# A change to a kernel

A Trainium2 kernel in raw Bass. Each change is traced through the code before it is run; then its result is given, and at the end why.

## The inputs

From the reference program:

~~~python
kernel_name = 'mk_adj_preln_d2_adj_r2_ce2e62'
_drawn_inputs = setup_inputs
def setup_inputs(seed: int=0):
    np.random.seed(seed)
    _w = jnp.asarray
    def _rec_inputs():
        import jax
        import jax.numpy as jnp
        _gk = jax.random.key(seed)
        x = -0.0005207 + 1.001 * jax.random.normal(jax.random.fold_in(_gk, 1), (4096, 128), jnp.float32)
        _w = (1.0 + jnp.arange(4096, dtype=jnp.float32)) ** (-0.5)
        _w = _w / _w.mean()
        _pij = jnp.clip(0.00195312 * _w[:, None] * _w[None, :], 0.0, 1.0)
        _a = jax.random.uniform(jax.random.fold_in(_gk, 2), (4096, 4096)) < _pij
        _a = jnp.logical_or(_a, jnp.eye(4096, dtype=bool))
        _af = _a.astype(jnp.float32)
        _af = _af * jax.random.uniform(jax.random.fold_in(_gk, 3), (4096, 4096), jnp.float32, 0.05, 1)
        adj = _af
        return (x, adj)
    x, adj = _rec_inputs()
    def _L0_gnn_setup():
        import jax, jax.numpy as jnp
        import numpy as np
        N = 8192
        IN_DIM = 128
        OUT_DIM = 128
        def _message(X, A, W):
            deg = jnp.sum(A, axis=1, keepdims=True)
            A_norm = A / jnp.where(deg > 0, deg, 1.0)
            return A_norm @ X @ W
        key = jax.random.key(seed)
        k1, k2, k3, k4 = jax.random.split(key, 4)
        X = jax.random.normal(k1, (N, IN_DIM), dtype=jnp.float32)
        A = jax.random.uniform(k2, (N, N), dtype=jnp.float32)
        W_in = jax.random.normal(k3, (IN_DIM, OUT_DIM), dtype=jnp.float32) / np.sqrt(IN_DIM)
        W_out = jax.random.normal(k4, (IN_DIM, OUT_DIM), dtype=jnp.float32) / np.sqrt(IN_DIM)
        return {'X': X, 'A': A, 'W_in': W_in, 'W_out': W_out}
    _L0_gnn_all = _L0_gnn_setup()
    _L0_gnn_in = {k: v for k, v in _L0_gnn_all.items() if k in ('W_in', 'W_out')}
    del _L0_gnn_all
    def _L1_gnn_setup():
        import jax, jax.numpy as jnp
        import numpy as np
        N = 8192
        U = 128
        AVG_DEGREE = 32
        key = jax.random.key(seed)
        kx, ka, kw = jax.random.split(key, 3)
        x = jax.random.normal(kx, (N, U), dtype=jnp.float32)
        adj = (jax.random.uniform(ka, (N, N)) < AVG_DEGREE / N).astype(jnp.float32)
        W = jax.random.normal(kw, (U, U), dtype=jnp.float32) * 0.05
        b = jnp.zeros((U,), dtype=jnp.float32)
        return {'x': x, 'adj': adj, 'W': W, 'b': b}
    _L1_gnn_all = _L1_gnn_setup()
    _L1_gnn_in = {k: v for k, v in _L1_gnn_all.items() if k in ('W', 'b')}
    del _L1_gnn_all
    return {'x': x, 'adj': adj, 'L0_gnn_W_in': _L0_gnn_in['W_in'], 'L0_gnn_W_out': _L0_gnn_in['W_out'], 'L1_gnn_W': _L1_gnn_in['W'], 'L1_gnn_b': _L1_gnn_in['b']}
def setup_inputs(seed=0):
    import zlib
    import numpy as np
    out = dict(_drawn_inputs(seed))
    spreads = {'L1_gnn_b': (0.0, 0.1)}
    factors = {}
    for name, (base, spread) in spreads.items():
        noise = np.random.default_rng([zlib.crc32(name.encode()), seed]).standard_normal(out[name].shape)
        drawn = base * np.exp(spread * noise) if base else spread * noise
        out[name] = jnp.asarray(drawn.astype(out[name].dtype))
    for name, factor in factors.items():
        out[name] = (out[name] * factor).astype(out[name].dtype)
    return out
~~~

## The kernel

This version passes the check below.

~~~python
from contextlib import ExitStack
import concourse.bass as bass
from concourse import mybir
F32, F32R = mybir.dt.float32, mybir.dt.float32r
ACT = mybir.ActivationFunctionType
ALU = mybir.AluOpType
AX = mybir.AxisListType
N = 4096
D = 128
P = 128
NQ, R = 4, 32
SPAN = 1024
HALF = 512
ITERS = N // SPAN
NCX = SPAN // P
C = N // P
STRIPS = HALF // R
QCOLS = SPAN // NQ
PIECES = 2 * C // NCX
UPP = 4
UNITS = PIECES * UPP
PASS_UNITS = ITERS * UNITS
SLOTS = 4
TDEPTH = 4
SLOT_OF = (0, 2, 3, 1)
LEAD = 2
DVE_NORMS = (0, 4)
WHOLE = UNITS // 2
LOAD = 16 * NQ
EPS = 1e-5
def natural_blocks(u):
    return () if u < 3 else (2 * u - 6, 2 * u - 5) if u < 6 else (u,)
def rows_summed(u):
    return (u - 1,) * (u > 0) + (u,) * (u == UNITS - 1)
def gnn_kernel(nc, x, adj, w_in, w_out, w_sage, bias, out):
    ctx = ExitStack()
    with ctx:
        def sb(name, shape, dt=F32):
            return ctx.enter_context(nc.sbuf_tensor(name, shape, dt))
        def bank(name):
            return ctx.enter_context(nc.psum_tensor(name, [P, HALF], F32))
        def sem(name):
            return ctx.enter_context(nc.semaphore(name))
        raw = sb("raw", [P, SLOTS, STRIPS * QCOLS])
        turned = sb("turned", [P, TDEPTH, 2, HALF])
        high = sb("high", [P, 4, HALF], F32R)
        low = sb("low", [P, 4, HALF], F32R)
        h_full = sb("h_full", [P, C, D])
        h_high = sb("h_high", [P, C, D], F32R)
        h_low = sb("h_low", [P, C, D], F32R)
        y_full = sb("y_full", [P, C // 2, D])
        y_high = sb("y_high", [P, C // 2, D], F32R)
        y_low = sb("y_low", [P, C // 2, D], F32R)
        x2 = sb("x2", [P, C, D])
        p2 = sb("p2", [P, C, D])
        w_in_sb = sb("w_in_sb", [P, D])
        w_out_sb = sb("w_out_sb", [P, D])
        w_sage_sb = sb("w_sage_sb", [P, D])
        bias_low = sb("bias_low", [1, D], F32R)
        bias_parts = sb("bias_parts", [2, 4, D], F32R)
        ones = sb("ones", [2, P], F32R)
        row_part = sb("row_part", [P, ITERS * C])
        col_part = sb("col_part", [P, 2 * ITERS * C])
        stats = sb("stats", [P, NCX, 6])
        mean_var = sb("mean_var", [P, NCX, 2])
        var = sb("var", [P, 2, NCX])
        std = sb("std", [P, 2, NCX])
        inv_std = sb("inv_std", [P, 2, NCX])
        shift = sb("shift", [P, 2, NCX])
        deg = sb("deg", [P, 2, C])
        positive = sb("positive", [P, 2, C])
        inv_deg = sb("inv_deg", [P, 2, C])
        stage = y_full[:, :, :].rearrange("p (z c q) (t s) -> p z c (q t) s", z=2, c=NCX, t=4)
        nat_high = y_high[:, 0:NCX, :].rearrange("p c d -> p (c d)")
        discard = y_high[:, NCX:2 * NCX, :].rearrange("p c d -> p (c d)")
        nat_low = y_low[:, :, :].rearrange("p (two c) d -> p two (c d)", two=2)
        x_rows = [x2, raw[:, 1, :].rearrange("p (c d) -> p c d", d=D)]
        small = p2[:, :, :].rearrange("p (z b) d -> p z (b d)", b=4)
        bias_row = p2[0:1, 0:4, :]
        late_stage = small[:, 2:4, :].rearrange("p z x -> p (z x)").rearrange(
            "p (c q s) -> p c q s", c=NCX, q=NQ)
        half_sum = [bank("half_sum0"), bank("half_sum1")]
        panel_sum = [bank("panel_sum0"), bank("panel_sum1")]
        project = [bank("project0"), bank("project1")]
        x_in = [sem(f"x_in{k}") for k in range(C // NCX)]
        w_loaded = sem("w_loaded")
        ones_set = sem("ones_set")
        bias_high_ready = sem("bias_high_ready")
        bias_low_ready = sem("bias_low_ready")
        bias_ready = sem("bias_ready")
        nat_low_ready = sem("nat_low_ready")
        slot_in = [sem(f"slot_in{i}") for i in range(SLOTS)]
        unit_turned = sem("unit_turned")
        high_ready = sem("high_ready")
        low_ready = sem("low_ready")
        pool_low_ready = sem("pool_low_ready")
        unit_used = sem("unit_used")
        natural_used = sem("natural_used")
        row_summed = sem("row_summed")
        half_staged = sem("half_staged")
        panel_staged = sem("panel_staged")
        project_done = sem("project_done")
        project_read = sem("project_read")
        dve_step = sem("dve_step")
        var_ready = sem("var_ready")
        std_ready = sem("std_ready")
        scale_ready = sem("scale_ready")
        h_written = sem("h_written")
        deg_ready = sem("deg_ready")
        x_added = sem("x_added")
        x_scaled = sem("x_scaled")
        h_high_ready = sem("h_high_ready")
        h_ready = sem("h_ready")
        y_high_ready = sem("y_high_ready")
        y_ready = sem("y_ready")
        swish_ready = sem("swish_ready")
        sum_ready = sem("sum_ready")
        stored = sem("stored")
        block = ctx.enter_context(nc.Block())
        def turned_slot(unit):
            return unit % TDEPTH
        def split_free(ps, unit):
            return unit - 1 if ps == 0 else unit - 3
        def splits(ps, v, u):
            before = ps * PASS_UNITS + v * UNITS + u
            return before if ps == 0 or (ps == 1 and isinstance(v, int) and v == 0 and u < WHOLE) else before - WHOLE
        def splits_of_kind(ps, v, u):
            before = ps * (PASS_UNITS // 2) + v * (UNITS // 2) + u // 2
            return before if ps == 0 else before - WHOLE // 2
        def whole_unit(ps, v, u):
            return ps == 1 and isinstance(v, int) and v == 0 and u < WHOLE
        def wait_unless_none(eng, sem_, value):
            if not isinstance(value, int) or value > 0:
                eng.wait_ge(sem_, value)
        def load_x_spans(eng, at, spans):
            for k in spans:
                for q in range(NQ):
                    r0 = SPAN * k + QCOLS * q
                    eng.dma_start(x_rows[at][R * q:R * (q + 1), NCX * k:NCX * (k + 1), :],
                                  x[r0:r0 + QCOLS, :].rearrange("(c r) d -> r c d", r=R)).then_inc(x_in[k], 16)
        @block.sync
        def _(sp):
            def load_turned(e, v, slot):
                h, k = divmod(e, C // NCX)
                for q in range(NQ):
                    src = adj[bass.ds(v * SPAN + h * HALF, HALF), SPAN * k + QCOLS * q:SPAN * k + QCOLS * (q + 1)]
                    sp.dma_start(raw[R * q:R * (q + 1), slot, :].rearrange("p (g x) -> p g x", g=STRIPS),
                                 src.rearrange("(g s) x -> s g x", s=R)).then_inc(slot_in[slot], 16)
            def load_natural(e, v, slot):
                k, hh = divmod(e, 2)
                for q in (1, 2, 3, 0):
                    r0 = SPAN * k + QCOLS * q + P * hh
                    src = adj[r0:r0 + P, bass.ds(v * SPAN, SPAN)]
                    sp.dma_start(raw[R * q:R * (q + 1), slot, :].rearrange("p (j x) -> p j x", j=4),
                                 src.rearrange("(j r) x -> r j x", r=R)).then_inc(slot_in[slot], 16)
            def load_x(at, spans):
                load_x_spans(sp, at, spans)
            def pass0(v, first=None):
                for e in range(PIECES):
                    n = v * PIECES + e
                    if not isinstance(n, int) or n >= 2:
                        sp.wait_ge(unit_turned, (n - 1) * UPP)
                    load_turned(e, v, 2 * (e % 2))
                    if not isinstance(n, int) or n >= 2:
                        sp.wait_ge(natural_used, (n - 1) * 4)
                        sp.wait_ge(row_summed, (n - 1) * 4)
                    if first is not None and e < 2:
                        load_x(0, (2 + e,))
                    load_natural(e, v, 2 * (e % 2) + 1)
                    if first is not None and e == 0:
                        first()
            def store(v, g):
                sp.wait_ge(sum_ready, v * 2 + g + 1)
                for q in range(NQ):
                    sp.dma_start(out[bass.ds(v * SPAN + QCOLS * q + P * g, P), :].rearrange("(j r) d -> r j d", r=R),
                                 x2[R * q:R * (q + 1), bass.ds(v * NCX + 4 * g, 4), :]).then_inc(stored, 16)
            def later_pass(ps, v, stores):
                for e in range(PIECES):
                    if ps == 1 and isinstance(v, int) and v == 0 and e < SLOTS:
                        if e == 0:
                            sp.wait_ge(unit_turned, PASS_UNITS - UPP)
                        elif e == 1:
                            sp.wait_ge(natural_used, ITERS * C - 4)
                            sp.wait_ge(row_summed, ITERS * C - 4)
                            load_x(1, range(C // NCX))
                            sp.wait_ge(unit_turned, PASS_UNITS)
                        elif e == 2:
                            sp.wait_ge(natural_used, ITERS * C)
                            sp.wait_ge(row_summed, ITERS * C)
                        else:
                            sp.wait_ge(x_added, C)
                    else:
                        sp.wait_ge(unit_turned, ps * PASS_UNITS + v * UNITS + (e - 3) * UPP)
                    load_turned(e, v, SLOT_OF[e % SLOTS])
                    if stores and e == 6:
                        store(v - 1, 0)
                        store(v - 1, 1)
            def load_weights():
                for dst, src in ((w_in_sb, w_in), (w_out_sb, w_out), (w_sage_sb, w_sage)):
                    sp.dma_start(dst[:, :], src).then_inc(w_loaded, 16)
                for j in range(4):
                    sp.dma_start(bias_row[:, j, :], bias.rearrange("(a d) -> a d", a=1)).then_inc(w_loaded, 16)
            load_x(0, (0, 1))
            pass0(0, load_weights)
            with sp.Fori(1, ITERS) as v:
                pass0(v)
            for ps in (1, 2):
                later_pass(ps, 0, False)
                with sp.Fori(1, ITERS) as v:
                    later_pass(ps, v, ps == 2)
            store(ITERS - 1, 0)
            store(ITERS - 1, 1)
            sp.wait_ge(stored, 2 * ITERS * LOAD)
        @block.vector
        def _(dve):
            steps = [0]
            def step(ins):
                steps[0] += 1
                ins.then_inc(dve_step, 1)
            def settle():
                dve.wait_ge(dve_step, steps[0])
            def turn(ps, v, u):
                unit = ps * PASS_UNITS + v * UNITS + u
                e, w = divmod(u, UPP)
                if ps == 0:
                    slot, loads = 2 * (e % 2), v * (PIECES // 2) + e // 2 + 1
                else:
                    slot = SLOT_OF[e % SLOTS]
                    loads = ITERS * PIECES // 2 + ((ps - 1) * ITERS + v) * (PIECES // SLOTS) + e // SLOTS + 1
                if w == 0:
                    dve.wait_ge(slot_in[slot], loads * LOAD)
                wait_unless_none(dve, unit_used, unit - TDEPTH + 1)
                src = raw[:, slot, :].rearrange("p (g x) -> p g x", g=STRIPS)[:, :, 64 * w:64 * (w + 1)]
                dst = turned[:, turned_slot(u), :, :].rearrange("p c (g s) -> p g c s", s=R)
                nc.vector.transpose(dst, src).then_inc(unit_turned, 1)
            def split_low(ps, v, u):
                unit = ps * PASS_UNITS + v * UNITS + u
                dve.wait_ge(high_ready, splits(ps, v, u) + 1)
                wait_unless_none(dve, unit_used, split_free(ps, unit))
                t = turned[:, turned_slot(u), :, :]
                if ps == 0:
                    nc.vector.tensor_tensor(low[:, 0:2, :], t, high[:, 0:2, :].bitcast(F32),
                                            ALU.subtract).then_inc(low_ready, 1)
                else:
                    nc.vector.tensor_tensor(low[:, u % 4, :], t[:, 1, :], high[:, u % 4, :].bitcast(F32),
                                            ALU.subtract).then_inc(low_ready, 1)
            def stage_half(v, h):
                dve.wait_ge(unit_used, v * UNITS + (h + 1) * (UNITS // 2))
                if h == 0:
                    wait_unless_none(dve, project_done, v * 4)
                nc.vector.tensor_copy(stage[:, 0, :, 2 * h:2 * h + 2, :].rearrange("p c q s -> p q c s"),
                                      half_sum[h][:, :].rearrange("p (q c s) -> p q c s", q=2, s=R)
                                      ).then_inc(half_staged, 1)
            def stage_panel(v):
                dve.wait_ge(natural_used, (v + 1) * C)
                for h in range(2):
                    last = nc.vector.tensor_copy(stage[:, 1, :, 2 * h:2 * h + 2, :].rearrange("p c q s -> p q c s"),
                                                 panel_sum[h][:, :].rearrange("p (q c s) -> p q c s", q=2, s=R))
                    last.then_inc(panel_staged, 1)
            def keep_project(v, g):
                dve.wait_ge(project_done, v * 4 + g + 1)
                dst = (x2 if g < 2 else p2)[:, :, :].rearrange("p c d -> p (c d)")
                nc.vector.tensor_copy(dst[:, bass.ds(v * SPAN + (g % 2) * HALF, HALF)],
                                      project[g % 2][:, :]).then_inc(project_read, 1)
            def split_natural(v, b):
                dve.wait_ge(row_summed, v * C + b + 1)
                wait_unless_none(dve, natural_used, v * C + b - 3)
                slot, j = 2 * (b // 4 % 2) + 1, b % 4
                nc.vector.tensor_tensor(nat_low[:, b // 2 % 2, :], raw[:, slot, SPAN * j:SPAN * (j + 1)],
                                        nat_high.bitcast(F32), ALU.subtract).then_inc(nat_low_ready, 1)
            def turn_ahead(ps, v, u):
                turn(ps, *((v, u) if u < UNITS else (v + 1, u - UNITS)))
            def pass0(v, prev, hooks={}):
                for u in range(UNITS):
                    turn_ahead(0, v, u + LEAD)
                    if u % 2 == 0:
                        split_low(0, v, u)
                    elif u > 1:
                        split_natural(v, u - 2)
                    if prev is not None and u == 2:
                        stage_half(prev, 1)
                        stage_panel(prev)
                    if prev is not None and u in (6, 8):
                        for g in (0, 1):
                            keep_project(prev, u - 6 + g)
                    if u == 17:
                        stage_half(v, 0)
                    if u in hooks:
                        hooks[u]()
                split_natural(v, C - 1)
            def norm_scale(src, call):
                g, side = call % ITERS, call % 2
                for j in range(NCX):
                    step(nc.vector.bn_stats(stats[:, j, :], src[:, NCX * g + j, :]))
                settle()
                for j in range(NCX):
                    step(nc.vector.bn_aggr(mean_var[:, j, :], stats[:, j, :]))
                settle()
                if call >= 2:
                    dve.wait_ge(h_written, call - 1)
                nc.vector.tensor_scalar(var[:, side, :], mean_var[:, :, 1], EPS, None, ALU.add).then_inc(var_ready, 1)
                dve.wait_ge(std_ready, call + 1)
                step(nc.vector.reciprocal(inv_std[:, side, :], std[:, side, :]))
                settle()
                if call not in DVE_NORMS:
                    nc.vector.scalar_tensor_tensor(out=shift[:, side, :], in0=mean_var[:, :, 0], scalar=-1.0,
                                                   in1=inv_std[:, side, :], op0=ALU.mult, op1=ALU.mult
                                                   ).then_inc(scale_ready, 1)
                    return
                if call == ITERS:
                    dve.wait_ge(unit_used, PASS_UNITS)
                    dve.wait_ge(natural_used, ITERS * C)
                for j in range(NCX):
                    ins = nc.vector.tensor_scalar(h_full[:, NCX * g + j, :], src[:, NCX * g + j, :],
                                                  mean_var[:, j, 0:1], inv_std[:, side, j:j + 1],
                                                  ALU.subtract, ALU.mult)
                ins.then_inc(scale_ready, 1)
                dve.wait_ge(scale_ready, call + 1)
            def first_norm(g):
                dve.wait_ge(x_in[g], LOAD)
                norm_scale(x_rows[0], g)
            def second_norm(g):
                blocks = range(NCX * g, NCX * (g + 1))
                if g == 0:
                    dve.wait_ge(x_in[g], 2 * LOAD)
                    for c in blocks:
                        nc.vector.scalar_tensor_tensor(out=x2[:, c, :], in0=x2[:, c, :], scalar=inv_deg[:, 0, c:c + 1],
                                                       in1=x_rows[1][:, c, :], op0=ALU.mult, op1=ALU.add
                                                       ).then_inc(x_added, 1)
                dve.wait_ge(x_added, NCX * (g + 1))
                dve.wait_ge(project_read, 4 * (g + 1))
                for c in blocks:
                    step(nc.vector.scalar_tensor_tensor(out=x2[:, c, :], in0=p2[:, c, :], scalar=inv_deg[:, 1, c:c + 1],
                                                        in1=x2[:, c, :], op0=ALU.mult, op1=ALU.add))
                settle()
                norm_scale(x2, ITERS + g)
            def split_bias():
                dve.wait_ge(bias_high_ready, 1)
                nc.vector.tensor_tensor(bias_low[:, :], bias_row[:, 0, :], bias_parts[0:1, 0, :].bitcast(F32),
                                        ALU.subtract).then_inc(bias_low_ready, 1)
            nc.vector.memset(ones[:, :].bitcast(F32), 1.0).then_inc(ones_set, 1)
            first_norm(0)
            turn(0, 0, 0)
            turn(0, 0, 1)
            pass0(0, None, {1: lambda: first_norm(1), 4: lambda: first_norm(2), 8: lambda: first_norm(3),
                            12: split_bias})
            with dve.Fori(1, ITERS) as v:
                pass0(v, v - 1)
            dve.wait_ge(row_summed, ITERS * C)
            dve.wait_ge(high_ready, PASS_UNITS)
            step(nc.vector.tensor_reduce(deg[:, 0, :], row_part[:, :].rearrange("p (v c) -> p c v", c=C),
                                         AX.X, ALU.add))
            step(nc.vector.tensor_reduce(deg[:, 1, :], col_part[:, :].rearrange("p (v c) -> p c v", c=C),
                                         AX.X, ALU.add))
            settle()
            step(nc.vector.tensor_scalar(positive[:, :, :], deg[:, :, :], 0.0, None, ALU.is_gt))
            settle()
            step(nc.vector.tensor_tensor(deg[:, :, :], deg[:, :, :], positive[:, :, :], ALU.mult))
            settle()
            step(nc.vector.tensor_tensor(deg[:, :, :], deg[:, :, :], positive[:, :, :], ALU.subtract))
            settle()
            step(nc.vector.tensor_scalar(deg[:, :, :], deg[:, :, :], 1.0, None, ALU.add))
            settle()
            nc.vector.reciprocal(inv_deg[:, :, :], deg[:, :, :]).then_inc(deg_ready, 1)
            dve.wait_ge(deg_ready, 1)
            second_norm(0)
            turn(1, 0, 2)
            turn(1, 0, 3)
            second_norm(1)
            def keep_last(z):
                keep_project(ITERS - 1, 2 * z)
                keep_project(ITERS - 1, 2 * z + 1)
            def finish_y(v):
                for g in range(2):
                    dve.wait_ge(y_high_ready, v * 2 + g + 1)
                    nc.vector.tensor_tensor(y_low[:, bass.ds(v * 4 + 2 * g, 2), :],
                                            small[:, g, 0:2 * D].rearrange("p (c d) -> p c d", d=D),
                                            y_high[:, bass.ds(v * 4 + 2 * g, 2), :].bitcast(F32),
                                            ALU.subtract).then_inc(y_ready, 1)
            def finish_out(v):
                for g in range(2):
                    dve.wait_ge(swish_ready, v * 2 + g + 1)
                    place = x2[:, bass.ds(v * NCX + 4 * g, 4), :]
                    nc.vector.tensor_tensor(place, small[:, g, :].rearrange("p (c d) -> p c d", d=D), place,
                                            ALU.add).then_inc(sum_ready, 1)
            def later_pass(ps, v, finish, turned_before=LEAD, hooks={}, last=False):
                for u in range(UNITS):
                    if u + LEAD >= turned_before and not (last and u + LEAD >= UNITS):
                        turn_ahead(ps, v, u + LEAD)
                    if u % 2 == 0 and not whole_unit(ps, v, u):
                        split_low(ps, v, u)
                    if finish is not None and u == 10:
                        finish()
                    if u in hooks:
                        hooks[u]()
            later_pass(1, 0, None, turned_before=4, hooks={
                3: lambda: keep_last(0), 4: lambda: second_norm(2), 5: lambda: keep_last(1),
                8: lambda: second_norm(3)})
            with dve.Fori(1, ITERS) as v:
                later_pass(1, v, lambda: finish_y(v - 1))
            later_pass(2, 0, lambda: finish_y(ITERS - 1))
            with dve.Fori(1, ITERS - 1) as v:
                later_pass(2, v, lambda: finish_out(v - 1))
            later_pass(2, ITERS - 1, lambda: finish_out(ITERS - 2), last=True)
            finish_out(ITERS - 1)
        @block.gpsimd
        def _(pool):
            def low_parts(ps, v, hooks={}):
                for u in range(1, UNITS, 2):
                    if u in hooks:
                        hooks[u]()
                    if whole_unit(ps, v, u):
                        continue
                    unit = ps * PASS_UNITS + v * UNITS + u
                    pool.wait_ge(high_ready, splits(ps, v, u) + 1)
                    wait_unless_none(pool, unit_used, split_free(ps, unit))
                    if ps == 0:
                        nc.gpsimd.tensor_tensor(low[:, 2:4, :], turned[:, turned_slot(u), :, :],
                                                high[:, 2:4, :].bitcast(F32), ALU.subtract).then_inc(pool_low_ready, 1)
                    else:
                        nc.gpsimd.tensor_tensor(low[:, u % 4, :], turned[:, turned_slot(u), 1, :],
                                                high[:, u % 4, :].bitcast(F32), ALU.subtract).then_inc(pool_low_ready, 1)
            def low_h(call):
                pool.wait_ge(h_high_ready, call + 1)
                group = slice(NCX * (call % ITERS), NCX * (call % ITERS + 1))
                nc.gpsimd.tensor_tensor(h_low[:, group, :], h_full[:, group, :], h_high[:, group, :].bitcast(F32),
                                        ALU.subtract).then_inc(h_ready, 1)
            def add_x(g):
                pool.wait_ge(x_in[g], 2 * LOAD)
                if g == ITERS - 1:
                    pool.wait_ge(project_read, 4 * ITERS - 2)
                for c in range(NCX * g, NCX * (g + 1)):
                    nc.gpsimd.tensor_scalar(x2[:, c, :], x2[:, c, :], inv_deg[:, 0, c:c + 1], 0.0,
                                            ALU.mult, ALU.add).then_inc(x_scaled, 1)
                pool.wait_ge(x_scaled, NCX * g)
                group = slice(NCX * g, NCX * (g + 1))
                nc.gpsimd.tensor_tensor(x2[:, group, :], x2[:, group, :], x_rows[1][:, group, :],
                                        ALU.add).then_inc(x_added, NCX)
            low_h(0)
            low_parts(0, 0, {3: lambda: low_h(1), 7: lambda: low_h(2), 11: lambda: low_h(3)})
            with pool.Fori(1, ITERS) as v:
                low_parts(0, v)
            pool.wait_ge(deg_ready, 1)
            for g in range(1, ITERS):
                pool.wait_ge(x_added, NCX)
                add_x(g)
                if g >= 2:
                    low_h(ITERS + g - 2)
            low_h(2 * ITERS - 2)
            low_h(2 * ITERS - 1)
            for ps in (1, 2):
                low_parts(ps, 0)
                with pool.Fori(1, ITERS) as v:
                    low_parts(ps, v)
        @block.scalar
        def _(act):
            def split_high(ps, v, u):
                if whole_unit(ps, v, u):
                    return
                unit = ps * PASS_UNITS + v * UNITS + u
                act.wait_ge(unit_turned, unit + 1)
                wait_unless_none(act, unit_used, split_free(ps, unit))
                t = turned[:, turned_slot(u), :, :]
                if ps == 0:
                    h, c = divmod(2 * u, C)
                    for j in range(2):
                        ins = nc.scalar.activation(
                            high[:, 2 * (u % 2) + j, :], t[:, j, :], ACT.Copy,
                            accum_out=col_part[:, bass.ds(v * 2 * C + h * C + c + j, 1)])
                    ins.then_inc(high_ready, 1)
                else:
                    nc.scalar.activation(high[:, u % 4, :], t[:, 1, :], ACT.Copy).then_inc(high_ready, 1)
            def sum_rows(v, b):
                e, j = divmod(b, 4)
                slot = 2 * (e % 2) + 1
                if j == 0:
                    act.wait_ge(slot_in[slot], (v * (PIECES // 2) + e // 2 + 1) * LOAD)
                if b % 2 == 0:
                    wait_unless_none(act, row_summed, v * C + b - 1)
                    out_ = discard
                else:
                    wait_unless_none(act, natural_used, v * C + b - 1)
                    out_ = nat_high
                nc.scalar.activation(out_, raw[:, slot, SPAN * j:SPAN * (j + 1)], ACT.Copy,
                                     accum_out=row_part[:, bass.ds(v * C + b, 1)]).then_inc(row_summed, 1)
            def write_h(call):
                g, side = call % ITERS, call % 2
                src = x_rows[0] if call < ITERS else x2
                act.wait_ge(var_ready, call + 1)
                nc.scalar.activation(std[:, side, :], var[:, side, :], ACT.Sqrt).then_inc(std_ready, 1)
                act.wait_ge(scale_ready, call + 1)
                group = slice(NCX * g, NCX * (g + 1))
                if call in DVE_NORMS:
                    nc.scalar.activation(h_full[:, group, :], h_full[:, group, :], ACT.Relu).then_inc(h_written, 1)
                else:
                    for j in range(NCX):
                        c = NCX * g + j
                        ins = nc.scalar.activation(h_full[:, c, :], src[:, c, :], ACT.Relu,
                                                   bias=shift[:, side, j:j + 1], scale=inv_std[:, side, j:j + 1])
                    ins.then_inc(h_written, 1)
                act.wait_ge(h_written, call + 1)
                nc.scalar.activation(h_high[:, group, :], h_full[:, group, :], ACT.Copy).then_inc(h_high_ready, 1)
            write_h(0)
            def pass0(v, hooks={}):
                for u in range(UNITS):
                    split_high(0, v, u)
                    if u in hooks:
                        hooks[u]()
                    for b in rows_summed(u):
                        sum_rows(v, b)
            def split_bias():
                act.wait_ge(w_loaded, 7 * 16)
                nc.scalar.activation(bias_parts[0:1, :, :], bias_row[:, :, :], ACT.Copy).then_inc(bias_high_ready, 1)
                act.wait_ge(bias_low_ready, 1)
                for j in range(4):
                    act.dma_start(bias_parts[1:2, j, :].bitcast(F32), bias_low[:, :].bitcast(F32)).then_inc(bias_ready, 16)
            pass0(0, {1: lambda: write_h(1), 4: lambda: write_h(2), 8: lambda: write_h(3), 12: split_bias})
            with act.Fori(1, ITERS) as v:
                pass0(v)
            write_h(ITERS)
            act.wait_ge(project_done, 4 * (ITERS - 1))
            act.wait_ge(unit_used, PASS_UNITS)
            nc.scalar.activation(stage[:, 0, :, 2:4, :].rearrange("p c q s -> p q c s"),
                                 half_sum[1][:, :].rearrange("p (q c s) -> p q c s", q=2, s=R),
                                 ACT.Copy).then_inc(half_staged, 1)
            act.wait_ge(natural_used, ITERS * C)
            for h in range(2):
                nc.scalar.activation(stage[:, 1, :, 2 * h:2 * h + 2, :].rearrange("p c q s -> p q c s"),
                                     panel_sum[h][:, :].rearrange("p (q c s) -> p q c s", q=2, s=R),
                                     ACT.Copy).then_inc(panel_staged, 1)
            for call in range(ITERS + 1, 2 * ITERS):
                write_h(call)
            def stage_half(ps, v, h):
                act.wait_ge(unit_used, (ps * ITERS + v) * UNITS + (h + 1) * (UNITS // 2))
                act.wait_ge(project_done, 4 * ITERS + ((ps - 1) * ITERS + v) * 2)
                nc.scalar.activation(late_stage[:, :, 2 * h:2 * h + 2, :].rearrange("p c q s -> p q c s"),
                                     half_sum[h][:, :].rearrange("p (q c s) -> p q c s", q=2, s=R),
                                     ACT.Copy).then_inc(half_staged, 1)
            def swish_y(v):
                for g in range(2):
                    act.wait_ge(project_done, 4 * ITERS + v * 2 + g + 1)
                    z = project[g][:, :].rearrange("p (b two d) -> p b two d", two=2, d=D)
                    nc.scalar.activation(y_full[:, bass.ds(v * 4 + 2 * g, 2), :], z[:, :, 0, :], ACT.Silu)
                    nc.scalar.activation(small[:, g, 0:2 * D].rearrange("p (c d) -> p c d", d=D), z[:, :, 1, :],
                                         ACT.Silu)
                    nc.scalar.activation(y_high[:, bass.ds(v * 4 + 2 * g, 2), :], z[:, :, 1, :],
                                         ACT.Silu).then_inc(y_high_ready, 1)
            def swish_out(v):
                for g in range(2):
                    act.wait_ge(project_done, 6 * ITERS + v * 2 + g + 1)
                    act.wait_ge(y_ready, 2 * ITERS)
                    nc.scalar.activation(small[:, g, :], project[g][:, :], ACT.Silu).then_inc(swish_ready, 1)
            def later_pass(ps, v, prev, swish):
                for u in range(UNITS):
                    split_high(ps, v, u)
                    if prev is not None and u == 3:
                        stage_half(prev[0], prev[1], 1)
                    if prev is not None and u == 8:
                        swish()
                    if u == 19:
                        stage_half(ps, v, 0)
            later_pass(1, 0, None, None)
            with act.Fori(1, ITERS) as v:
                later_pass(1, v, (1, v - 1), lambda: swish_y(v - 1))
            later_pass(2, 0, (1, ITERS - 1), lambda: swish_y(ITERS - 1))
            with act.Fori(1, ITERS) as v:
                later_pass(2, v, (2, v - 1), lambda: swish_out(v - 1))
            stage_half(2, ITERS - 1, 1)
            swish_out(ITERS - 1)
        @block.tensor
        def _(pe):
            def turned_unit(ps, v, u):
                unit = ps * PASS_UNITS + v * UNITS + u
                h, c = divmod(2 * u, C)
                if u % (UNITS // 2) == 0:
                    wait_unless_none(pe, half_staged, (ps * ITERS + v) * 2 + h - 1)
                acc = half_sum[h][:, :]
                if whole_unit(ps, v, u):
                    pe.wait_ge(unit_turned, unit + 1)
                    for j in range(2):
                        ins = nc.tensor.matmul(acc, h_full[:, c + j, :], turned[:, turned_slot(u), j, :],
                                               start=c + j == 0, stop=c + j == C - 1)
                    return ins
                pe.wait_ge(high_ready, splits(ps, v, u) + 1)
                pe.wait_ge((low_ready, pool_low_ready)[u % 2], splits_of_kind(ps, v, u) + 1)
                if ps > 0:
                    whole = h_full[:, c, :] if ps == 1 else y_full[:, c // 2, :]
                    nc.tensor.matmul(acc, whole, turned[:, turned_slot(u), 0, :], start=c == 0, stop=False)
                for j in range(2) if ps == 0 else (1,):
                    s = 2 * (u % 2) + j if ps == 0 else u % 4
                    if ps < 2:
                        hh, hl = h_high[:, c + j, :], h_low[:, c + j, :]
                    else:
                        hh, hl = y_high[:, c // 2, :], y_low[:, c // 2, :]
                    nc.tensor.matmul(acc, hh, high[:, s, :], start=ps == 0 and c + j == 0, stop=False)
                    nc.tensor.matmul(acc, hh, low[:, s, :], start=False, stop=False)
                    ins = nc.tensor.matmul(acc, hl, high[:, s, :], start=False, stop=c + j == C - 1)
                return ins
            def natural(v, b):
                e, j = divmod(b, 4)
                slot = 2 * (e % 2) + 1
                if j == 0:
                    pe.wait_ge(slot_in[slot], (v * (PIECES // 2) + e // 2 + 1) * LOAD)
                if b == 0:
                    wait_unless_none(pe, panel_staged, v * 2)
                if b % 2 == 1:
                    pe.wait_ge(nat_low_ready, v * (C // 2) + b // 2 + 1)
                for hh in range(2):
                    acc, half = panel_sum[hh][:, :], slice(HALF * hh, HALF * (hh + 1))
                    if b % 2 == 0:
                        ins = nc.tensor.matmul(acc, h_full[:, b, :], raw[:, slot, SPAN * j:SPAN * (j + 1)][:, half],
                                               start=b == 0, stop=False)
                    else:
                        nc.tensor.matmul(acc, h_high[:, b, :], nat_high[:, half], start=False, stop=False)
                        nc.tensor.matmul(acc, h_high[:, b, :], nat_low[:, b // 2 % 2, half], start=False, stop=False)
                        ins = nc.tensor.matmul(acc, h_low[:, b, :], nat_high[:, half], start=False, stop=b == C - 1)
                ins.then_inc(natural_used, 1)
            def weights0(v, z):
                pe.wait_ge(half_staged, v * 2 + 2)
                pe.wait_ge(panel_staged, v * 2 + 2)
                for g in range(2):
                    if z == 1:
                        pe.wait_ge(project_read, v * 4 + g + 1)
                    for j in range(4):
                        ins = nc.tensor.matmul(project[g][:, D * j:D * (j + 1)],
                                               stage[:, z, 4 * g + j, :, :].rearrange("p q s -> p (q s)"),
                                               (w_in_sb if z == 0 else w_out_sb)[:, :], start=True, stop=True)
                    ins.then_inc(project_done, 1)
            def later_weights(ps, v):
                pe.wait_ge(half_staged, (ps * ITERS + v) * 2 + 2)
                for g in range(2):
                    pe.wait_ge(*((project_read, 4 * ITERS) if ps == 1 else (y_high_ready, 2 * ITERS)))
                    nc.tensor.matmul(project[g][:, :], ones[:, :], bias_parts[:, :, :].rearrange("p j d -> p (j d)"),
                                     start=True, stop=False)
                    for j in range(4):
                        ins = nc.tensor.matmul(project[g][:, D * j:D * (j + 1)],
                                               late_stage[:, 4 * g + j, :, :].rearrange("p q s -> p (q s)"),
                                               w_sage_sb[:, :], start=False, stop=j == 3)
                    ins.then_inc(project_done, 1)
            def pass0(v, prev):
                for u in range(UNITS):
                    if u < UNITS // 2 and isinstance(v, int) and u % 4 == 0:
                        pe.wait_ge(h_ready, u // 4 + 1)
                    ins = turned_unit(0, v, u)
                    ins.then_inc(unit_used, 1)
                    for b in natural_blocks(u):
                        natural(v, b)
                    if prev is not None and u in (3, 5):
                        weights0(prev, (u - 3) // 2)
            pass0(0, None)
            pe.wait_ge(w_loaded, 7 * 16)
            pe.wait_ge(ones_set, 1)
            pe.wait_ge(bias_ready, 4 * 16)
            with pe.Fori(1, ITERS) as v:
                pass0(v, v - 1)
            def later_pass(ps, v, prev):
                for u in range(UNITS):
                    if whole_unit(ps, v, u) and u % 4 == 0:
                        pe.wait_ge(h_written, ITERS + u // 4 + 1)
                    if isinstance(v, int) and ps == 1 and v == 0 and u == WHOLE:
                        pe.wait_ge(h_ready, 2 * ITERS)
                    if isinstance(v, int) and ps == 2 and v == 0 and u < UNITS // 2 and u % 4 == 0:
                        pe.wait_ge(y_ready, 2 * (u // 4 + 1))
                    ins = turned_unit(ps, v, u)
                    ins.then_inc(unit_used, 1)
                    if prev is not None and u == 4:
                        later_weights(*prev)
                    if isinstance(v, int) and ps == 1 and v == 0 and u in (1, 3):
                        weights0(ITERS - 1, u // 2)
            later_pass(1, 0, None)
            with pe.Fori(1, ITERS) as v:
                later_pass(1, v, (1, v - 1))
            later_pass(2, 0, (1, ITERS - 1))
            with pe.Fori(1, ITERS) as v:
                later_pass(2, v, (2, v - 1))
            later_weights(2, ITERS - 1)
_INS = ["x", "adj", "L0_gnn_W_in", "L0_gnn_W_out", "L1_gnn_W", "L1_gnn_b"]
def kernel(**inputs):
    import numpy as _np
    import concourse.bacc as _bacc
    from concourse import mybir as _mybir
    from concourse.bass_utils import run_bass_kernel_spmd as _run
    nc = _bacc.Bacc("TRN2", target_bir_lowering=False, num_devices=1)
    arrays, args = {}, []
    for name in _INS:
        a = _np.ascontiguousarray(inputs[name])
        arrays[f"in_{name}_dram"] = a
        args.append(nc.dram_tensor(f"in_{name}_dram", a.shape, _mybir.dt.from_np(a.dtype), kind="ExternalInput").ap())
    args.append(nc.dram_tensor("out_0_dram", (4096, 128), _mybir.dt.float32, kind="ExternalOutput").ap())
    gnn_kernel(nc, *args)
    r = _run(nc, [arrays], core_ids=[0])
    return r.results[0]["out_0_dram"]
~~~

## The check

Each version is built for the chip and then run in the instruction-level simulator with its race detector on. The run must end, and the outputs must be finite and agree with the reference within bounds. A version can fail by a data race, a semaphore race, a deadlock, NaN or inf, wrong values, a read of memory that it has not written, or a refusal by the build. The simulator fills memory that was never written with NaN and refuses most reads of bytes that still belong to an earlier tile. The race detector takes semaphore waits and drains, with what follows from them, as order. Queue order serves between TensorE's matmuls and transposes, except in the row-tile case below; on another engine it does not order a compute instruction's write after an earlier compute instruction's read, whatever the distance. It also counts as data races, when nothing orders them, two engines on one PSUM bank and 32-partition quadrant, reads included; two matmuls from different row tiles of one tiling mode into one bank and quadrant; and two Pool instructions in which different Q7 cores both read or both write the same 16 partitions, the cores being counted from each operand's start partition. A wait on an engine's compute instruction covers its earlier compute instructions. Most reads of SBUF or PSUM bytes last written under another tensor's name are refused, padding included.

## Change 1, to the kernel above

~~~diff
--- before.py
+++ after.py
@@ -29,9 +29,7 @@
 LOAD = 16 * NQ
 EPS = 1e-5
 def natural_blocks(u):
-    return () if u < 3 else (2 * u - 6, 2 * u - 5) if u < 6 else (u,)
-def rows_summed(u):
-    return (u - 1,) * (u > 0) + (u,) * (u == UNITS - 1)
+    return {0: (), 1: (), 2: (), 3: (0, 1), 4: (2, 3), 5: (4,), UNITS - 1: (C - 2, C - 1)}.get(u, (u - 1,))
 def gnn_kernel(nc, x, adj, w_in, w_out, w_sage, bias, out):
     ctx = ExitStack()
     with ctx:
@@ -71,8 +69,7 @@
         positive = sb("positive", [P, 2, C])
         inv_deg = sb("inv_deg", [P, 2, C])
         stage = y_full[:, :, :].rearrange("p (z c q) (t s) -> p z c (q t) s", z=2, c=NCX, t=4)
-        nat_high = y_high[:, 0:NCX, :].rearrange("p c d -> p (c d)")
-        discard = y_high[:, NCX:2 * NCX, :].rearrange("p c d -> p (c d)")
+        nat_high = y_high[:, :, :].rearrange("p (two c) d -> p two (c d)", two=2)
         nat_low = y_low[:, :, :].rearrange("p (two c) d -> p two (c d)", two=2)
         x_rows = [x2, raw[:, 1, :].rearrange("p (c d) -> p c d", d=D)]
         small = p2[:, :, :].rearrange("p (z b) d -> p z (b d)", b=4)
@@ -82,6 +79,7 @@
         half_sum = [bank("half_sum0"), bank("half_sum1")]
         panel_sum = [bank("panel_sum0"), bank("panel_sum1")]
         project = [bank("project0"), bank("project1")]
+        discard = ctx.enter_context(nc.psum_tensor("discard", [P, SPAN], F32))
         x_in = [sem(f"x_in{k}") for k in range(C // NCX)]
         w_loaded = sem("w_loaded")
         ones_set = sem("ones_set")
@@ -267,7 +265,7 @@
                 wait_unless_none(dve, natural_used, v * C + b - 3)
                 slot, j = 2 * (b // 4 % 2) + 1, b % 4
                 nc.vector.tensor_tensor(nat_low[:, b // 2 % 2, :], raw[:, slot, SPAN * j:SPAN * (j + 1)],
-                                        nat_high.bitcast(F32), ALU.subtract).then_inc(nat_low_ready, 1)
+                                        nat_high[:, b // 2 % 2, :].bitcast(F32), ALU.subtract).then_inc(nat_low_ready, 1)
             def turn_ahead(ps, v, u):
                 turn(ps, *((v, u) if u < UNITS else (v + 1, u - UNITS)))
             def pass0(v, prev, hooks={}):
@@ -275,8 +273,8 @@
                     turn_ahead(0, v, u + LEAD)
                     if u % 2 == 0:
                         split_low(0, v, u)
-                    elif u > 1:
-                        split_natural(v, u - 2)
+                    else:
+                        split_natural(v, u)
                     if prev is not None and u == 2:
                         stage_half(prev, 1)
                         stage_panel(prev)
@@ -287,7 +285,6 @@
                         stage_half(v, 0)
                     if u in hooks:
                         hooks[u]()
-                split_natural(v, C - 1)
             def norm_scale(src, call):
                 g, side = call % ITERS, call % 2
                 for j in range(NCX):
@@ -477,10 +474,10 @@
                     act.wait_ge(slot_in[slot], (v * (PIECES // 2) + e // 2 + 1) * LOAD)
                 if b % 2 == 0:
                     wait_unless_none(act, row_summed, v * C + b - 1)
-                    out_ = discard
+                    out_ = discard[:, :]
                 else:
-                    wait_unless_none(act, natural_used, v * C + b - 1)
-                    out_ = nat_high
+                    wait_unless_none(act, natural_used, v * C + b - 3)
+                    out_ = nat_high[:, b // 2 % 2, :]
                 nc.scalar.activation(out_, raw[:, slot, SPAN * j:SPAN * (j + 1)], ACT.Copy,
                                      accum_out=row_part[:, bass.ds(v * C + b, 1)]).then_inc(row_summed, 1)
             def write_h(call):
@@ -506,8 +503,7 @@
                     split_high(0, v, u)
                     if u in hooks:
                         hooks[u]()
-                    for b in rows_summed(u):
-                        sum_rows(v, b)
+                    sum_rows(v, u)
             def split_bias():
                 act.wait_ge(w_loaded, 7 * 16)
                 nc.scalar.activation(bias_parts[0:1, :, :], bias_row[:, :, :], ACT.Copy).then_inc(bias_high_ready, 1)
@@ -611,9 +607,9 @@
                         ins = nc.tensor.matmul(acc, h_full[:, b, :], raw[:, slot, SPAN * j:SPAN * (j + 1)][:, half],
                                                start=b == 0, stop=False)
                     else:
-                        nc.tensor.matmul(acc, h_high[:, b, :], nat_high[:, half], start=False, stop=False)
+                        nc.tensor.matmul(acc, h_high[:, b, :], nat_high[:, b // 2 % 2, half], start=False, stop=False)
                         nc.tensor.matmul(acc, h_high[:, b, :], nat_low[:, b // 2 % 2, half], start=False, stop=False)
-                        ins = nc.tensor.matmul(acc, h_low[:, b, :], nat_high[:, half], start=False, stop=b == C - 1)
+                        ins = nc.tensor.matmul(acc, h_low[:, b, :], nat_high[:, b // 2 % 2, half], start=False, stop=b == C - 1)
                 ins.then_inc(natural_used, 1)
             def weights0(v, z):
                 pe.wait_ge(half_staged, v * 2 + 2)
~~~

### Trace

1. The diff, hunk by hunk.
   - `natural_blocks` gets a new table and `rows_summed` is removed: PE's order of natural blocks, `natural_used`.
   - `nat_high` becomes all of `y_high` as [P, 2, 1024] F32R, and the SBUF `discard` goes.
   - A new PSUM tensor `discard`, [P, 1024] F32, is added.
   - `split_natural` reads `nat_high[:, b // 2 % 2, :]`.
   - DVE `pass0` calls `split_natural(v, u)` at every odd u, and the trailing `split_natural(v, C - 1)` goes.
   - `sum_rows` writes `discard[:, :]` for even b and a `nat_high` half for odd b, with the odd wait moved to `v * C + b - 3`.
   - ACT `pass0` calls `sum_rows(v, u)` in place of the loop over `rows_summed(u)`.
   - The PE `natural` matmuls read the selected `nat_high` half.

2. Constants. C = 32, NCX = 8, PIECES = 2*32/8 = 8, UPP = 4, UNITS = 32. The table of `natural_blocks` gives nothing for u = 0..2, then (0,1), (2,3), (4), then u-1 for u = 6..30 (blocks 5..29), then (30,31) at u = 31. Each block 0..31 occurs once and in order, so `natural_used` still rises by 32 per trip. In trip 0 the h data is in time: natural(0) at u = 3 follows `pe.wait_ge(h_ready, u // 4 + 1)` with value 1; natural(8) of group 1 runs at u = 9, after h_ready 3; natural(24) at u = 25 follows h_ready 4. Closed.

3. Does PSUM hold the new tensor? Six tensors of [P, 512] F32 take 2048 bytes each, or 12288 bytes. `discard` takes 1024*4 = 4096 bytes. The sum is 16384 bytes, and the Trainium skill's PSUM page gives 8 banks of 2 KiB, 16 KiB per partition. It fits exactly on the printed sizes. ScalarE may write PSUM with a 4-byte dtype, by the same page, so the operand is legal. No other engine touches these two banks, so no bank collision arises from them.

4. Is the write after write on `discard` ordered? Even b waits `row_summed >= v*C + b - 1`. For b = 2 in trip 0 that is 1, reached when b = 0 has completed. For b = 0 in trip 1 it is 31, reached when b = 30 has completed. The accumulators go to separate columns of `row_part`. Ordered by that semaphore.

5. Are the two halves of `nat_high` reused safely? Block b uses half b//2 % 2, so its previous user is b - 4. Block 5 (half 0) waits `natural_used >= 2`, which covers natural(1). Block 1 in trip 1 (half 0) waits 30, which covers natural(29); 29//2 = 14 is half 0. Block 3 waits 32, covering natural(31) in half 1. The DVE read of the half precedes the matmuls through `nat_low_ready`, which natural(odd b) awaits. `nat_low` uses the same b - 3 count. These reuses are ordered.

6. The new DVE placement: can `split_natural(v, u)` at u be met? It waits `row_summed >= v*C + u + 1`, so ACT must have finished `sum_rows(v, u)` of the same u. In the steady state, take u = 7 in a dynamic trip, counting within the trip. ACT first needs unit_turned 8, which DVE gave at u = 5, and unit_used 6 from PE unit 5. Then `sum_rows(7)` needs natural_used 4, given by PE at u = 4. DVE at u = 7 has `turn_ahead` to 9, which needs unit_used 6. PE at unit 5 needs only the Pool low part and natural(4). Nothing there waits on DVE's split of block 7. At the end, natural(31) at PE u = 31 needs split_natural(31), which needs sum_rows(31) and so natural_used 28, given at PE u = 28. The steady state closes without a cycle.

7. Trip 0 has hooks, so does the order around them still agree? The DVE call is `pass0(0, None, {1: lambda: first_norm(1), 4: ..., 8: ..., 12: split_bias})`; its hooks run at the end of the body, by `if u in hooks: hooks[u]()`, after the split. The ACT call is `pass0(0, {1: lambda: write_h(1), 4: ..., 8: ..., 12: split_bias})`; there the order is `split_high(0, v, u)`, then `hooks[u]()`, then `sum_rows(v, u)`.

   Key 1 is odd, so both engines meet it in a body that now also holds block 1.

   - DVE, u = 1: `turn_ahead` turns unit 3, which needs unit_used 3 - 4 + 1 = 0, so no wait. Then `split_natural(0, 1)` executes `dve.wait_ge(row_summed, 0 + 1 + 1)`, value 2. `first_norm(1)` stands after it.
   - ACT: `write_h(0)` is served by DVE's earlier `first_norm(0)`. At u = 0 comes `split_high`, then `sum_rows(0, 0)`, which brings row_summed to 1. At u = 1 comes `split_high`, then `write_h(1)`: `act.wait_ge(var_ready, call + 1)`, value 2. `sum_rows(0, 1)` stands after it.

8. Could another instruction supply either value? `var_ready` is incremented only in `norm_scale`, once per call. Before the wait only `first_norm(0)` has run, so the value is 1; the second increment is in `first_norm(1)`, behind DVE's wait. `row_summed` is incremented only in `sum_rows`, so it stays at 1; the second increment is behind ACT's wait. Each engine follows its own instruction stream, and the Trainium skill's architecture page has engines synchronize only through semaphores; neither stream can go past its wait. DVE awaits ACT's block 1, and ACT awaits DVE's norm 1.

9. Was that cycle absent before? The old DVE body had `elif u > 1`, so u = 1 went straight to `first_norm(1)`, and the first split was block 1 at u = 3. The old `rows_summed(1)` was `(0,)`, so block 1 was summed at ACT u = 2, after the hook. Both delays are gone. Hooks at 4, 8 and 12 fall on even u, where DVE issues `split_low` rather than a natural split; that needs only `high_ready`, produced before ACT's hook. Only key 1 closes a cycle.

10. Is something else met before it? The accesses up to then are the weight and x loads, norm 0, turns 0..3, the first splits and one `discard` write by ACT alone. `nat_high` has not been written or read yet. The raw slot 1 used for `x_rows[1]` is a later matter. The PE's natural(0) at u = 3 can at most wait. No earlier race or unwritten read appears in the changed lines.

11. Weighing. Banks, halves and counts all close; the fault that remains is the circular wait at u = 1 of the first trip, present on every schedule. The forecast is a run that stops: DVE on row_summed 2, ACT on var_ready 2, with PE, Pool and SP waiting behind them.

Verdict before the run: it deadlocks (chance of passing: 3 in 100).

### Result

The version deadlocked.

~~~text
DeadlockException: Deadlock detected!
simulate(): machine quiescent with 30 timeline(s) still parked — deadlock:
  core 0 I-1207: parked on SemWait { wait: SyncWait { sync_type: semaphore, id: 120, ant_name: Some("row_summed"), wait_mode: sem_ge_imm, wait_value: Some(2), wait_reg: None }, receive_overhead_ns: 7 }
  core 0 I-2818: parked on SemWait { wait: SyncWait { sync_type: semaphore, id: 133, ant_name: Some("h_high_ready"), wait_mode: sem_ge_imm, wait_value: Some(2), wait_reg: None }, receive_overhead_ns: 35 }
  core 0 I-3294: parked on SemWait { wait: SyncWait { sync_type: semaphore, id: 126, ant_name: Some("var_ready"), wait_mode: sem_ge_imm, wait_value: Some(2), wait_reg: None }, receive_overhead_ns: 8 }
[cut]
~~~

## Trying a fix

Step 8 of the trace already found the fault. In the message, DVE is parked on `row_summed` 2 in `split_natural(0, 1)`, ACT on `var_ready` 2 in `write_h(1)`, and Pool's wait on `h_high_ready` 2 follows from `low_h(1)`; the message is cut after these. Running ACT's `sum_rows(v, u)` before its hook supplies `row_summed` 2.

~~~diff
--- before.py
+++ after.py
@@ -502,7 +502,7 @@
                 for u in range(UNITS):
                     split_high(0, v, u)
+                    sum_rows(v, u)
                     if u in hooks:
                         hooks[u]()
-                    sum_rows(v, u)
             def split_bias():
                 act.wait_ge(w_loaded, 7 * 16)
~~~

Block 1 now brings `row_summed` to 2 before ACT waits for norm 1, so DVE reaches `first_norm(1)`. The new risk is a sum that needs a later norm: blocks 4, 8 and 12 now precede hooks. Their loads need at most `natural_used` 8, given at PE u = 8 with `h_ready` 3, before hook 12. The half counts and the full PSUM also close; a hidden race in the new buffers remains the smaller risk. Chance of passing: 88 in 100.

The patched version passed the check.

The pass confirms the reordering on the simulator's run, while no chip run was made. The patch cures the fault and keeps the whole change. It gives up ACT's hook-first order: at u = 1, 4, 8 and 12 the hook now follows that block's row sum. Running DVE's hook before `split_natural(v, u)` is another place to mend; that was not run. No run tested a single hunk of the change alone.

## Why change 1 failed

The rule that decides the case is that of step 8: each engine's stream stops at an unmet wait, and here each awaited increment stood behind the other engine's wait. In the original kernel `elif u > 1` let DVE reach `first_norm(1)` without a natural split, so ACT's hook-first order was harmless.

A chip would hang too (not run); the Trainium skill's hang-debugging page lists unsatisfiable semaphore waits as a cause.

The trace in hindsight. Steps 7 and 8 decided it.

Step 6 is false in "PE at unit 5 needs only the Pool low part and natural(4)": unit 5 also waits `high_ready`, and natural(4) is issued after unit 5, in the same loop body; PE must first pass naturals 0 to 3.

Step 9 is false in "that needs only `high_ready`": `split_low` also waits `unit_used`, 3 at u = 4, which PE's unit 2 supplies without the hook. Its finding that key 1 alone closes a cycle stands.

Step 10's list of accesses is incomplete: it leaves out the `adj` loads into `raw`, the memset of `ones` and PE's matmuls of units 0 and 1. PE then stops at unit 2 on `high_ready` 3, so it never reaches natural(0). The step's finding of no earlier fault stands.

The patched version's simulator pass settles the other doubts, bank space and half reuse, for the check only.

To carry over. When a change moves a wait or its producer within a loop body that also runs hooks, list for the hooked trips what each engine issues before and after its hook, and check that the waits do not close a cycle, in which each side's wait stands in front of what the other side is waiting for, directly or through further engines. One such wait in one direction is harmless: in the patched version DVE's wait for `row_summed` 2 still stands in front of `first_norm(1)`, but ACT supplies that count before it waits.
